# A change to a kernel

A Trainium2 kernel in Tile for eight cores. Each change is traced through the code before it is run; then its result is given, and at the end why.

## The inputs

From the reference program:

~~~python
kernel_name = 'mk_cond_resid_d1_seqx_r4_ac04f9'
~~~

The reference program's inputs, by name, type and shape, before any split over the cores:

~~~text
x: bfloat16 [32, 64, 1024]
cond_512: bfloat16 [32, 128]
L0_cond_weights: bfloat16 [4, 64, 64, 3]
L0_cond_biases: bfloat16 [4, 64]
L0_cond_mod_w: bfloat16 [4, 64, 128]
L0_cond_mod_b: bfloat16 [4, 64]
~~~

## The kernel

This version passes the check below.

~~~python
from contextlib import ExitStack
import concourse.bass as bass
from concourse import mybir
from concourse.libnrt import (
    PhysicalAddress,
    get_dma_mask_from_physical,
    logical_to_physical_core_id,
)
F32 = mybir.dt.float32
BF16 = mybir.dt.bfloat16
ACT = mybir.ActivationFunctionType
OP = mybir.AluOpType
E = mybir.EngineType
L = 1024
PAD = 3
EPS = 1e-8 * 64 * 9
CK = [1.0, 6.0, 15.0, 20.0, 15.0, 6.0, 1.0]
CHUNKS = [(256, 256), (512, 256), (768, 256), (0, 256)]
PIECES = [(252, 516), (516, 772), (772, 1024), (0, 252)]
GROUPS = [(1, 3), (3, 6), (6, 8)]
def input_shard_spec():
    ax = ("core_a", "core_b", "hbm")
    return {"x": (ax, None, None), "cond_512": (ax, None)}
def kernel(tc, ins, outs):
    nc = tc.nc
    x, style = ins["x"], ins["cond_512"]
    w, bias = ins["L0_cond_weights"], ins["L0_cond_biases"]
    mw, mb = ins["L0_cond_mod_w"], ins["L0_cond_mod_b"]
    out = outs[0]
    pe, dve, act, pool = nc.tensor, nc.vector, nc.scalar, nc.gpsimd
    H = (slice(0, 64), slice(64, 128))
    with tc.sbuf_pool(name="sb", bufs=1) as sb, tc.psum_pool(name="ps", bufs=1) as ps:
        n_bank, sent = [0], [0]
        def bank(shape, tag):
            n_bank[0] += 1
            return ps.tile(shape, F32, name=f"bk{n_bank[0]}", tag=tag, bufs=1)
        T = lambda shape, dt, name: sb.tile(shape, dt, name=name)
        zero = T([128, 64], BF16, "zero")
        STY = T([4, 128], BF16, "STY")
        MB = T([128, 64], BF16, "MB")
        BI = T([64, 64], BF16, "BI")
        warm = T([128, 1], F32, "warm")
        eps = T([128, 1], F32, "eps")
        mw_sb = T([128, 2, 128], BF16, "mw_sb")
        w_sb = T([128, 4, 192], BF16, "w_sb")
        X = T([128, 2, L], BF16, "X")
        ident = T([128, 128], BF16, "ident")
        I2 = T([128, 64], BF16, "I2")
        CI = T([128, 7, 64], BF16, "CI")
        Y = T([128, 2, L + 2 * PAD], BF16, "Y")
        Ye = T([128, 2, 16], BF16, "Ye")
        Z = T([128, 2, 20], F32, "Z")
        Y2 = T([128, 2, 16], BF16, "Y2")
        Y3 = T([128, 2, 16], F32, "Y3")
        Rcv = [T([128, 7, 2, wd], BF16, f"rcv{j}") for j, (_, wd) in enumerate(CHUNKS)]
        O = [T([128, 2, wd], BF16, f"O{j}") for j, (_, wd) in enumerate(CHUNKS)]
        styT = T([128, 2, 2, 2], BF16, "styT")
        sty8 = styT[:].rearrange("p h a t -> p (h a t)")
        mwT = T([128, 4, 64], BF16, "mwT")
        WT = T([128, 4, 3, 64], BF16, "WT")
        SQ = T([64, 4, 3, 64], BF16, "SQ")
        s2q = T([64, 4, 8], BF16, "s2q")
        s16 = T([128, 4, 4], F32, "s16")
        s_all = T([64, 4, 8], F32, "s_all")
        sq = T([128, 4, 8], F32, "sq")
        dp = T([128, 4, 8], F32, "dp")
        DPOS = {2: 0, 0: 1, 1: 2, 3: 3}
        d16 = lambda l: dp[:, DPOS[l]]
        mbT = T([128, 4], F32, "mbT")
        W1s = T([128, 2, 3, 64], BF16, "W1s")
        B0 = T([128, 2, 3, 64], BF16, "B0")
        V = T([128, 2, 5, 64], BF16, "V")
        W2c = T([128, 9, 64], BF16, "W2c")
        G = T([128, 2, 7, 64], BF16, "G")
        e23 = T([128, 2], F32, "e23")
        dd = T([128, 2], F32, "dd")
        db = T([128, 2], F32, "db")
        eb0 = T([128, 2, 2], F32, "eb0")
        es = T([128, 2, 2], F32, "es")
        eb = T([128, 2, 2], F32, "eb")
        sv = T([64, 8], BF16, "sv")
        v3 = T([64, 8], F32, "v3")
        v3b = T([64, 8], BF16, "v3b")
        bt = T([128, 2], F32, "bt")
        btt = T([128, 2], F32, "btt")
        XB = T([128, 2, L], F32, "XB")
        XE = T([128, 2, 2, 2], F32, "XE")
        XBe = T([128, 2, 2, 5], BF16, "XBe")
        wv = w[:, :, :, :].rearrange("l o c k -> o l (c k)")
        xv = x[:, :, :].rearrange("(t h) c l -> t (h c) l", h=2)
        wk = lambda rows, l, k: w_sb[rows, l - rows.start // 64].rearrange("p (c k) -> p k c", k=3)[:, k]
        flat = lambda ap: ap.rearrange("p a b c -> p (a b c)")
        with ExitStack() as stack:
            stack.enter_context(tc.manual_schedule(engines={E.PE, E.DVE, E.Activation, E.Pool, E.SP}))
            S = bank([128, 256], "S")
            pdv = S[:, 64:96].rearrange("p (l n) -> p l n", l=4)
            p_b = S[:, 96:104]
            p_b2 = S[:, 104:106]
            E1 = bank([128, 256], "E1")
            psv = E1[:, 0:32].rearrange("p (l n) -> p l n", l=4)
            p_st = E1[:, 32:40].rearrange("p (a h t) -> p a h t", a=2, h=2)
            ez = [b[:, 140:180].rearrange("p (t s n) -> p t s n", t=2, s=2) for b in (S, E1)]
            e3 = [b[:, 180:204].rearrange("p (t s n) -> p t s n", t=2, s=2) for b in (S, E1)]
            e4 = [b[:, 204:208].rearrange("p (s n) -> p s n", s=2) for b in (S, E1)]
            def smm(dst, lhsT, rhs, start=False, stop=True):
                pe.matmul(dst, lhsT, rhs, start=start, stop=stop, skip_group_check=True)
            def mm2(dst, lhsT, rhs, **kw):
                for c in range(2):
                    pe.matmul(dst[H[c]], lhsT, rhs, **kw)
            def fill(dst, n, cols):
                for _ in range(n):
                    mm2(dst[:, 0:cols], zero[:], zero[:, 0:1].to_broadcast([128, cols]), start=True, stop=True)
            def fill4(p0, p1, cols):
                for r in range(2):
                    for c in range(2):
                        pe.matmul(
                            (p0, p1)[r][H[c], 0:cols], zero[H[r]], zero[H[r], 0:1].to_broadcast([64, cols]),
                            start=True, stop=True,
                        )
            dve.memset(zero[:], 0.0)
            dve.memset(MB[:], 0.0)
            dve.memset(eps[:], EPS)
            dve.memset(BI[:], 0.0)
            nc.sync.dma_start(
                out=mw_sb[:], in_=mw[:, :, :].rearrange("l c s -> (l c) s").rearrange("(p a) s -> p a s", a=2)
            )
            nc.scalar.dma_start(out=w_sb[0:64, 2:3], in_=wv[:, 2:3])
            nc.gpsimd.dma_start(out=STY[:], in_=style[:, :])
            nc.sync.dma_start(out=MB[0:4], in_=mb[:, :])
            nc.gpsimd.dma_start(out=w_sb[0:64, 3:4], in_=wv[:, 3:4])
            w01 = wv[:, 0:2]
            w01 = bass.AP(w01.tensor, w01.offset, [[64 * 192, 2]] + [list(d) for d in w01.ap])
            nc.sync.dma_start(out=w_sb[:, 0:2], in_=w01)
            nc.sync.dma_start(out=BI[0:4], in_=bias[:, :])
            nc.sync.dma_start(out=X[:, 0], in_=xv[0])
            nc.sync.dma_start(out=X[:, 1], in_=xv[1])
            act.activation(warm[:], zero[:, 0:1], ACT.Sqrt)
            pool.memset(ident[:], 0.0)
            pool.affine_select(
                out=ident[:], in_=ident[:], compare_op=OP.not_equal, fill=1.0,
                base=0, pattern=[[-1, 128]], channel_multiplier=1,
            )
            cc = stack.enter_context(
                tc.collective(
                    replica_groups=[list(range(8))], shared_outs=[r[:] for r in Rcv], sems=7 * (len(CHUNKS) + 1) + 1
                )
            )
            for ap in (Ye[:], Z[:], Y2[:], Y3[:], Y[:, :, 0:PAD], Y[:, :, L + PAD :]):
                pool.memset(ap, 0.0)
            dve.tensor_tensor(I2[:], ident[:, 0:64], ident[:, 64:128], op=OP.add)
            fill(bank([128, 512], "E0"), 8, 256)
            p_mw = [bank([128, 128], t) for t in ("b0", "b4")]
            for a in range(2):
                pe.matmul(p_mw[a][:], mw_sb[:, a], ident[:], start=True, stop=True)
            pe.matmul(p_st[:, 0], STY[:], ident[0:4, 0:4], start=True, stop=True)
            pe.matmul(p_st[:, 1], STY[:], ident[0:4, 0:4].rearrange("p (t h) -> p h t", t=2), start=True, stop=True)
            mwv = mwT[:].rearrange("p l c -> p (l c)").rearrange("p (q a) -> p a q", a=2)
            act.copy(mwv[:, 1], p_mw[1][:])
            dve.tensor_copy(mwv[:, 0], p_mw[0][:])
            dve.tensor_copy(styT[:].rearrange("p h a t -> p a h t"), p_st)
            for k in range(7):
                dve.tensor_scalar(CI[:, k], I2[:], CK[k] / 32.0, None, op0=OP.mult)
            p_w2, p_w3m = bank([128, 3, 64], "b1"), bank([128, 256], "b2")
            p_w3, p_mb = p_w3m[:, 0:192].rearrange("p (k o) -> p k o", k=3), p_w3m[:, 192:196]
            p_w01 = bank([128, 2, 3, 64], "b3")
            p_wt = {0: p_w01[:, 0], 1: p_w01[:, 1], 2: p_w2[:], 3: p_w3}
            def w_transpose(l):
                for k in range(3):
                    mm2(p_wt[l][:, k], wk(H[0], l, k), ident[0:64, 0:64], start=True, stop=True)
            w_transpose(2)
            for i, l in enumerate((2, 3, 1, 0)):
                smm(psv[H[0], l], mwT[:, l], sty8, start=(i == 0), stop=False)
                smm(psv[H[1], l, 0:4], mwT[:, l], sty8[:, 4:8], start=(i == 0), stop=False)
            for c in range(2):
                smm(psv[H[c]], MB[:], ident[:, 0:4].unsqueeze(2).to_broadcast([128, 4, 8]))
            w_transpose(3)
            for c in range(2):
                smm(p_mb[H[c]], BI[:], ident[0:64, 0:4], start=True)
            w_transpose(0)
            act.activation(SQ[:, 2], p_wt[2][0:64], ACT.Square)
            act.activation(s2q[:], psv[0:64], ACT.Square)
            dve.tensor_copy(WT[:, 3], p_wt[3])
            dve.tensor_copy(s16[:], psv[:, :, 0:4])
            dve.tensor_copy(s_all[:], psv[0:64])
            dve.tensor_copy(mbT[:], p_mb)
            pool.tensor_tensor(SQ[:, 3], WT[0:64, 3], WT[0:64, 3], op=OP.mult)
            pool.tensor_tensor(e23[:], s16[:, 2, 2:4], s16[:, 1, 2:4], op=OP.mult)
            def demod(l):
                i = DPOS[l]
                own = s2q[:, l, 4:8]
                own = bass.AP(own.tensor, own.offset, [list(own.ap[0]), [0, 2], [1, 4]])
                for k in range(3):
                    smm(pdv[H[0], i], SQ[:, l, k], s2q[:, l], start=(l == 2 and k == 0), stop=(k == 2))
                    smm(
                        pdv[H[1], i].rearrange("p (a n) -> p a n", a=2), SQ[:, l, k], own,
                        start=(l == 2 and k == 0), stop=(k == 2),
                    )
            def root(i0, i1):
                act.activation(sq[:, i0:i1], pdv[:, i0:i1], ACT.Sqrt, bias=eps[:])
            def recip(i0, i1):
                dve.reciprocal(dp[:, i0:i1], sq[:, i0:i1])
            demod(2)
            w_transpose(1)
            root(0, 1)
            act.activation(SQ[:, 0:2], p_w01[0:64], ACT.Square)
            recip(0, 1)
            for t in range(2):
                dve.tensor_scalar(
                    B0[:, t], WT[:, 3], s16[:, 3, t : t + 1], d16(2)[:, t : t + 1], op0=OP.mult, op1=OP.mult
                )
            for t in range(2):
                act.activation(W1s[:, t], p_wt[0], ACT.Copy, scale=s16[:, 0, 2 + t : 3 + t])
            act.copy(WT[:, 2], p_wt[2])
            pA = bank([128, 5, 64], "b4")
            pB = bank([128, 4, 64], "E0")
            for i, t in enumerate((2, 0, 1)):
                for up in (0, 1):
                    par = (up + t) % 2
                    Ks = list(range(par, 7, 2))
                    pos = (Ks[0] - t + 2 - up) // 2
                    for c in range(2):
                        pe.matmul(
                            (pA, pB)[up][H[c], pos : pos + len(Ks)], wk(H[up], 1, t), CI[H[up], par:7:2],
                            start=(i == 0), stop=(i == 2), skip_group_check=True,
                        )
            fill4(bank([128, 512], "b0"), E1, 256)
            demod(0)
            demod(1)
            root(1, 3)
            dve.tensor_copy(W2c[:, 0:5], pA[:])
            act.copy(W2c[:, 5:9], pB[:])
            recip(1, 3)
            pool.tensor_scalar(sv[:], s_all[:, 2], mbT[0:64, 1:2], None, op0=OP.mult)
            pV = [bank([128, 5, 64], t) for t in ("b0", "b2")]
            for t3 in range(3):
                for r in range(2):
                    for c in range(2):
                        pe.matmul(
                            pV[r][H[c], t3 : t3 + 3], wk(H[r], 2, t3), B0[H[r], c],
                            start=(t3 == 0), stop=(t3 == 2), skip_group_check=True,
                        )
            def v_evac(s0):
                dve.tensor_scalar(V[:, 0, s0:5:2], pV[0][:, s0:5:2], e23[:, 0:1], None, op0=OP.mult)
                act.activation(V[:, 1, s0:5:2], pV[1][:, s0:5:2], ACT.Copy, scale=e23[:, 1:2])
            v_evac(0)
            v_evac(1)
            dve.tensor_tensor(dd[:], d16(0)[:, 0:2], d16(1)[:, 0:2], op=OP.mult)
            dve.tensor_scalar(db[:], d16(1)[:, 0:2], mbT[:, 0:1], None, op0=OP.mult)
            def conv1_taps(j, p, qs):
                c0, c1 = PIECES[j]
                for q in qs:
                    lo, hi = max(c0, -q), min(c1, L - q)
                    for r in range(2):
                        for c in range(2):
                            pe.matmul(
                                p[r][H[c], lo - c0 : hi - c0], W1s[H[r], c, q + 1], X[H[r], c, lo + q : hi + q],
                                start=(q == 0), stop=(q == 1), skip_group_check=True,
                            )
            def conv1(j, tags, qs=(0, -1, 1)):
                p = [bank([128, 512], t) for t in tags]
                conv1_taps(j, p, qs)
                return p
            def conv1_out(j, p):
                c0, c1 = PIECES[j]
                src = [p[r][:, 0 : c1 - c0] for r in range(2)]
                dst = [Y[:, r, PAD + c0 : PAD + c1] for r in range(2)]
                dve.tensor_scalar(dst[0], src[0], dd[:, 0:1], db[:, 0:1], op0=OP.mult, op1=OP.add)
                act.activation(dst[1], src[1], ACT.Identity, scale=dd[:, 1:2], bias=db[:, 1:2])
            pc = conv1(0, ("b1", "b3"))
            demod(3)
            root(3, 4)
            recip(3, 4)
            conv1_out(0, pc)
            pG = [bank([128, 7, 64], t) for t in ("b4", "E0")]
            us = [-2, 0, 2, 4, 6, -1, 1, 3, 5]
            for i, u in enumerate(us):
                s0 = u % 2
                ns = 3 if s0 == 0 else 2
                q0 = (s0 + u - 4) // 2 + 3
                for r in range(2):
                    for c in range(2):
                        pe.matmul(
                            pG[r][H[c], q0 : q0 + ns], W2c[H[r], i], V[H[r], c, s0:5:2],
                            start=(i == 0), stop=(i == 8), skip_group_check=True,
                        )
                if i == 5:
                    for k in range(3):
                        smm(p_b[0:64], WT[0:64, 2, k], sv[:], stop=(k == 2))
            dve.scalar_tensor_tensor(v3[:], p_b[0:64], 2.0, d16(2)[0:64], op0=OP.mult, op1=OP.mult)
            dve.scalar_tensor_tensor(v3b[:], v3[:], mbT[0:64, 2:3], s_all[:, 3], op0=OP.add, op1=OP.mult)
            pc1 = conv1(1, ("b0", "b2"))
            for k in range(3):
                for c in range(2):
                    smm(p_b2[H[c]], WT[0:64, 3, k], v3b[:, 4 * c + 2 : 4 * c + 4], stop=(k == 2))
            for qs in (slice(2, 4), slice(0, 2), slice(4, 7)):
                dve.tensor_copy(G[:, 0, qs], pG[0][:, qs])
                act.copy(G[:, 1, qs], pG[1][:, qs])
            dve.tensor_tensor(bt[:], p_b2, d16(3)[:, 2:4], op=OP.mult)
            dve.tensor_scalar(btt[:], bt[:], mbT[:, 3:4], None, op0=OP.add)
            def xb(j, t, eng):
                a, b = CHUNKS[j][0], sum(CHUNKS[j])
                if eng is act:
                    act.activation(XB[:, t, a:b], X[:, t, a:b], ACT.Identity, bias=btt[:, t : t + 1])
                else:
                    eng.tensor_scalar(XB[:, t, a:b], X[:, t, a:b], btt[:, t : t + 1], None, op0=OP.add)
            xe_src = X[:].rearrange("p t (a b) -> p t a b", b=2)[:, :, 0:512:511]
            pool.tensor_scalar(XE[:], xe_src, mbT[:, 3:4], None, op0=OP.add)
            for i, l in enumerate((1, 2)):
                pool.tensor_scalar(eb0[:, i], s16[:, l + 1, 0:2], (0.25, 0.125)[i], None, op0=OP.mult)
                pool.tensor_tensor(
                    es[:, i], eb0[:, i], s16[:, 1, 0:2] if i == 0 else d16(2)[:, 0:2], op=OP.mult
                )
                pool.tensor_scalar(eb[:, i], eb0[:, i], mbT[:, l : l + 1], None, op0=OP.mult)
            conv1_out(1, pc1)
            xb(0, 0, act)
            xb(0, 1, act)
            def main(j, tags):
                c0, wd = CHUNKS[j]
                p = [bank([128, wd], t) for t in tags]
                for i, q in enumerate((3, 2, 0, 1, 4, 5, 6)):
                    for r in range(2):
                        for c in range(2):
                            pe.matmul(
                                p[r][H[c]], G[H[r], c, q], Y[H[r], c, c0 + q : c0 + q + wd],
                                start=(i == 0), stop=(i == 6),
                            )
                return p
            def finish(j, p, ts=(0, 1)):
                c0, wd = CHUNKS[j]
                lo, hi = (2 if c0 == 0 else 0), (wd - 2 if c0 + wd == L else wd)
                for r in ts:
                    dve.scalar_tensor_tensor(
                        O[j][:, r, lo:hi], p[r][:, lo:hi], d16(3)[:, 2 + r : 3 + r], XB[:, r, c0 + lo : c0 + hi],
                        op0=OP.mult, op1=OP.add,
                    )
            def send(j, t0=0, t1=2, last=False):
                sems = cc.sems[7 * sent[0] : 7 * sent[0] + 7]
                sent[0] += 1
                for arm in tc.SwitchCoreId([E.Pool], n=256):
                    rank = arm.logical % 8
                    node = arm.node_id_4
                    phys = [logical_to_physical_core_id(arm.logical - rank + i, node) for i in range(8)]
                    if rank:
                        mask = get_dma_mask_from_physical(phys[rank], phys[0])
                        pa = PhysicalAddress.from_phys(phys[0], node_id=node)
                        cc.remote_dma(
                            Rcv[j][:, rank - 1, t0:t1], O[j][:, t0:t1], remote_sem=sems[rank - 1],
                            pid=pa.pnc, routing_id=pa.rid,
                            dma_engine_mask=mask, local_sem=cc.sems[-1],
                        )
                        if last:
                            cc.wait_inc(
                                cc.sems[-1], sent[0] * mask.bit_count(),
                                acquire_for_writing=[o[:] for o in O], block_collective=True,
                            )
                    else:
                        cc.wait_entry_barrier(synchronizes=[Rcv[j][:, :, t0:t1]])
                        for s in range(7):
                            n = get_dma_mask_from_physical(phys[s + 1], phys[0]).bit_count()
                            cc.wait_inc(sems[s], n, acquire=[Rcv[j][:, s, t0:t1]])
            ov = out[:, :, :].rearrange("(q h) c l -> (h c) q l", h=2)
            pid, pid_act = nc.sync.partition_id(), nc.scalar.partition_id()
            def store(j, r0, r1, t0=0, t1=2, on_act=False):
                c0, wd = CHUNKS[j]
                if r0 == 0:
                    dst, src = ov[:, t0:t1, c0 : c0 + wd], O[j][:, t0:t1]
                elif t1 - t0 == 2:
                    dst = ov[:, 2 * r0 : 2 * r1, c0 : c0 + wd]
                    src = Rcv[j][:, r0 - 1 : r1 - 1].rearrange("p r t c -> p (r t) c")
                else:
                    dst = ov[:, 2 * r0 + t0 : 2 * r1 : 2, c0 : c0 + wd]
                    src = Rcv[j][:, r0 - 1 : r1 - 1, t0]
                if r0 == 0 or on_act:
                    nc.scalar.dma_start(out=dst, in_=src, cond=(pid_act == 0))
                else:
                    nc.sync.dma_start(out=dst, in_=src, cond=(pid == 0))
            def scale_edge(dst, src, i, n):
                for r in range(2):
                    for t in range(2):
                        d_ = sides(dst[:, t : t + 1])[H[r], 0]
                        s_, sc, bi = src[r][H[r], t, :, 0:n], es[H[r], i, t : t + 1], eb[H[r], i, t : t + 1]
                        if r:
                            act.activation(d_, s_, ACT.Identity, scale=sc, bias=bi)
                        else:
                            dve.tensor_scalar(d_, s_, sc, bi, op0=OP.mult, op1=OP.add)
            def blur(dst, src4, n, nm):
                a = T([128, 2, 2, n], F32, nm + "a")
                b = T([128, 2, 2, n], F32, nm + "b")
                pool.tensor_tensor(a[:], src4[:, :, :, 1 : 1 + n], src4[:, :, :, 2 : 2 + n], op=OP.add)
                pool.tensor_tensor(b[:], src4[:, :, :, 0:n], src4[:, :, :, 3 : 3 + n], op=OP.add)
                pool.tensor_scalar(flat(a[:]), flat(a[:]), 3.0, None, op0=OP.mult)
                pool.tensor_tensor(dst, a[:], b[:], op=OP.add)
            sides = lambda ap: ap.rearrange("p t (s e) -> p t s e", s=2)
            p0 = main(0, ("b1", "b3"))
            ec = [b[:, 112:124] for b in (S, E1)]
            for i, q in enumerate((0, -1, 1)):
                n, o_ = (6, 0) if q == 0 else (5, (1 - q) // 2)
                for r in range(2):
                    for c in range(2):
                        src = X[H[r], c, o_ + q : o_ + q + n]
                        src = bass.AP(src.tensor, src.offset, [list(src.ap[0]), [1018, 2], [1, n]])
                        smm(
                            ec[r][H[c]].rearrange("p (s n) -> p s n", s=2)[:, :, o_ : o_ + n], W1s[H[r], c, q + 1],
                            src, stop=(i == 2),
                        )
            for t in range(2):
                finish(0, p0, (t,))
                send(0, t, t + 1)
            dve.tensor_scalar(Ye[:, 0, 1:13], ec[0], dd[:, 0:1], db[:, 0:1], op0=OP.mult, op1=OP.add)
            act.activation(Ye[:, 1, 1:13], ec[1], ACT.Identity, scale=dd[:, 1:2], bias=db[:, 1:2])
            xb(1, 0, act)
            xb(1, 1, act)
            store(0, 0, 1)
            p1 = main(1, ("b4", "E0"))
            for r in range(2):
                for k, o_, n, a in ((0, 0, 5, 1), (2, 0, 5, 0), (1, 1, 4, 1)):
                    pe.matmul(
                        ez[r][H[r], :, :, o_ : o_ + 2 * n - 1 : 2], wk(H[r], 1, k), sides(Ye[:])[H[r], :, :, a : a + n],
                        start=(r == 1 and k == 0), stop=(k == 1), skip_group_check=True,
                    )
            pc = conv1(2, ("b0", "b2"))
            scale_edge(Z[:, :, 1:19], ez, 0, 9)
            finish(1, p1)
            blur(sides(Y2[:, :, 1:15]), sides(Z[:]), 7, "b2")
            send(1)
            conv1_out(2, pc)
            pc = conv1(3, ("b1", "b3"))
            conv1_out(3, pc)
            store(1, 0, 1)
            for r in range(2):
                for k in range(3):
                    pe.matmul(
                        e3[r][H[r]], WT[H[r], 2, k], sides(Y2[:])[H[r], :, :, k : k + 6],
                        start=False, stop=(k == 2), skip_group_check=True,
                    )
            p2 = main(2, ("b0", "b2"))
            scale_edge(Y3[:, :, 2:14], e3, 1, 6)
            xb(2, 0, act)
            xb(2, 1, act)
            blur(XBe[:], sides(Y3[:]), 5, "b3")
            p3 = main(3, ("b4", "E0"))
            finish(2, p2)
            xb(3, 0, act)
            xb(3, 1, act)
            for k in range(3):
                for r in range(2):
                    for c in range(2):
                        pe.matmul(
                            e4[r][H[c]], WT[H[r], 3, k], XBe[H[r], c, :, k : k + 3 : 2],
                            start=(r == 1 and k == 0), stop=(k == 2), skip_group_check=True,
                        )
            def edge_out(sd, j, a):
                for r in range(2):
                    dve.scalar_tensor_tensor(
                        O[j][:, r, a : a + 2], e4[r][:, sd], d16(3)[:, 2 + r : 3 + r], XE[:, r, sd],
                        op0=OP.mult, op1=OP.add,
                    )
            edge_out(1, 2, 254)
            send(2)
            store(2, 0, 1)
            edge_out(0, 3, 0)
            finish(3, p3)
            send(3, last=True)
            store(3, 0, 1)
            for t in range(2):
                for g in ((1, 3), (3, 6), (6, 8)) if t == 0 else ((1, 4), (4, 8)):
                    store(0, *g, t, t + 1)
            for j in range(1, len(CHUNKS)):
                for g in GROUPS:
                    store(j, *g)
~~~

## The check

Each version is built for the chip and then run in the instruction-level simulator with its race detector on. The run must end, and the outputs must be finite and agree with the reference within bounds. A version can fail by a data race, a semaphore race, a deadlock, NaN or inf, wrong values, a read of memory that it has not written, or a refusal by the build. The simulator fills memory that was never written with NaN and refuses most reads of bytes that still belong to an earlier tile. Tile gives a tile its slot at its first write; tiles of one tag take their slots in the order in which the code first writes them, while other ready work may be reordered; a deadlock over slots is found when the kernel is built.

## Change 1, to the kernel above

~~~diff
--- before.py
+++ after.py
@@ -81,7 +81,6 @@
         sv = T([64, 8], BF16, "sv")
         v3 = T([64, 8], F32, "v3")
         v3b = T([64, 8], BF16, "v3b")
-        bt = T([128, 2], F32, "bt")
         btt = T([128, 2], F32, "btt")
         XB = T([128, 2, L], F32, "XB")
         XE = T([128, 2, 2, 2], F32, "XE")
@@ -96,7 +95,7 @@
             pdv = S[:, 64:96].rearrange("p (l n) -> p l n", l=4)
             p_b = S[:, 96:104]
             p_b2 = S[:, 104:106]
-            E1 = bank([128, 256], "E1")
+            E1 = bank([128, 512], "E1")
             psv = E1[:, 0:32].rearrange("p (l n) -> p l n", l=4)
             p_st = E1[:, 32:40].rearrange("p (a h t) -> p a h t", a=2, h=2)
             ez = [b[:, 140:180].rearrange("p (t s n) -> p t s n", t=2, s=2) for b in (S, E1)]
@@ -148,12 +147,15 @@
             for ap in (Ye[:], Z[:], Y2[:], Y3[:], Y[:, :, 0:PAD], Y[:, :, L + PAD :]):
                 pool.memset(ap, 0.0)
             dve.tensor_tensor(I2[:], ident[:, 0:64], ident[:, 64:128], op=OP.add)
-            fill(bank([128, 512], "E0"), 8, 256)
+            FB = bank([128, 512], "E0")
+            fill(FB, 8, 256)
             p_mw = [bank([128, 128], t) for t in ("b0", "b4")]
             for a in range(2):
                 pe.matmul(p_mw[a][:], mw_sb[:, a], ident[:], start=True, stop=True)
+            fill(FB, 1, 128)
             pe.matmul(p_st[:, 0], STY[:], ident[0:4, 0:4], start=True, stop=True)
             pe.matmul(p_st[:, 1], STY[:], ident[0:4, 0:4].rearrange("p (t h) -> p h t", t=2), start=True, stop=True)
+            fill4(FB, S, 192)
             mwv = mwT[:].rearrange("p l c -> p (l c)").rearrange("p (q a) -> p a q", a=2)
             act.copy(mwv[:, 1], p_mw[1][:])
             dve.tensor_copy(mwv[:, 0], p_mw[0][:])
@@ -164,9 +166,10 @@
             p_w3, p_mb = p_w3m[:, 0:192].rearrange("p (k o) -> p k o", k=3), p_w3m[:, 192:196]
             p_w01 = bank([128, 2, 3, 64], "b3")
             p_wt = {0: p_w01[:, 0], 1: p_w01[:, 1], 2: p_w2[:], 3: p_w3}
-            def w_transpose(l):
+            def w_transpose(l, spare=True):
                 for k in range(3):
                     mm2(p_wt[l][:, k], wk(H[0], l, k), ident[0:64, 0:64], start=True, stop=True)
+                    mm2((FB, S)[spare][:, 0:64], zero[H[1]], zero[H[1], 0:64], start=True, stop=True)
             w_transpose(2)
             for i, l in enumerate((2, 3, 1, 0)):
                 smm(psv[H[0], l], mwT[:, l], sty8, start=(i == 0), stop=False)
@@ -174,15 +177,12 @@
             for c in range(2):
                 smm(psv[H[c]], MB[:], ident[:, 0:4].unsqueeze(2).to_broadcast([128, 4, 8]))
             w_transpose(3)
-            for c in range(2):
-                smm(p_mb[H[c]], BI[:], ident[0:64, 0:4], start=True)
-            w_transpose(0)
             act.activation(SQ[:, 2], p_wt[2][0:64], ACT.Square)
             act.activation(s2q[:], psv[0:64], ACT.Square)
+            dve.tensor_copy(WT[:, 2], p_wt[2])
             dve.tensor_copy(WT[:, 3], p_wt[3])
             dve.tensor_copy(s16[:], psv[:, :, 0:4])
             dve.tensor_copy(s_all[:], psv[0:64])
-            dve.tensor_copy(mbT[:], p_mb)
             pool.tensor_tensor(SQ[:, 3], WT[0:64, 3], WT[0:64, 3], op=OP.mult)
             pool.tensor_tensor(e23[:], s16[:, 2, 2:4], s16[:, 1, 2:4], op=OP.mult)
             def demod(l):
@@ -199,10 +199,15 @@
                 act.activation(sq[:, i0:i1], pdv[:, i0:i1], ACT.Sqrt, bias=eps[:])
             def recip(i0, i1):
                 dve.reciprocal(dp[:, i0:i1], sq[:, i0:i1])
+            fill4(FB, S, 128)
             demod(2)
-            w_transpose(1)
+            w_transpose(0, False)
+            w_transpose(1, False)
+            for c in range(2):
+                smm(p_mb[H[c]], BI[:], ident[0:64, 0:4], start=True)
             root(0, 1)
             act.activation(SQ[:, 0:2], p_w01[0:64], ACT.Square)
+            dve.tensor_copy(mbT[:], p_mb)
             recip(0, 1)
             for t in range(2):
                 dve.tensor_scalar(
@@ -210,7 +215,6 @@
                 )
             for t in range(2):
                 act.activation(W1s[:, t], p_wt[0], ACT.Copy, scale=s16[:, 0, 2 + t : 3 + t])
-            act.copy(WT[:, 2], p_wt[2])
             pA = bank([128, 5, 64], "b4")
             pB = bank([128, 4, 64], "E0")
             for i, t in enumerate((2, 0, 1)):
@@ -223,13 +227,11 @@
                             (pA, pB)[up][H[c], pos : pos + len(Ks)], wk(H[up], 1, t), CI[H[up], par:7:2],
                             start=(i == 0), stop=(i == 2), skip_group_check=True,
                         )
-            fill4(bank([128, 512], "b0"), E1, 256)
             demod(0)
             demod(1)
-            root(1, 3)
+            demod(3)
+            root(1, 4)
             dve.tensor_copy(W2c[:, 0:5], pA[:])
-            act.copy(W2c[:, 5:9], pB[:])
-            recip(1, 3)
             pool.tensor_scalar(sv[:], s_all[:, 2], mbT[0:64, 1:2], None, op0=OP.mult)
             pV = [bank([128, 5, 64], t) for t in ("b0", "b2")]
             for t3 in range(3):
@@ -243,7 +245,9 @@
                 dve.tensor_scalar(V[:, 0, s0:5:2], pV[0][:, s0:5:2], e23[:, 0:1], None, op0=OP.mult)
                 act.activation(V[:, 1, s0:5:2], pV[1][:, s0:5:2], ACT.Copy, scale=e23[:, 1:2])
             v_evac(0)
+            recip(1, 4)
             v_evac(1)
+            act.copy(W2c[:, 5:9], pB[:])
             dve.tensor_tensor(dd[:], d16(0)[:, 0:2], d16(1)[:, 0:2], op=OP.mult)
             dve.tensor_scalar(db[:], d16(1)[:, 0:2], mbT[:, 0:1], None, op0=OP.mult)
             def conv1_taps(j, p, qs):
@@ -267,11 +271,7 @@
                 dve.tensor_scalar(dst[0], src[0], dd[:, 0:1], db[:, 0:1], op0=OP.mult, op1=OP.add)
                 act.activation(dst[1], src[1], ACT.Identity, scale=dd[:, 1:2], bias=db[:, 1:2])
             pc = conv1(0, ("b1", "b3"))
-            demod(3)
-            root(3, 4)
-            recip(3, 4)
-            conv1_out(0, pc)
-            pG = [bank([128, 7, 64], t) for t in ("b4", "E0")]
+            pG = [bank([128, 7, 64], "b4"), E1[:, 0:448].rearrange("p (q o) -> p q o", q=7)]
             us = [-2, 0, 2, 4, 6, -1, 1, 3, 5]
             for i, u in enumerate(us):
                 s0 = u % 2
@@ -283,20 +283,26 @@
                             pG[r][H[c], q0 : q0 + ns], W2c[H[r], i], V[H[r], c, s0:5:2],
                             start=(i == 0), stop=(i == 8), skip_group_check=True,
                         )
-                if i == 5:
+                if i == 2:
                     for k in range(3):
                         smm(p_b[0:64], WT[0:64, 2, k], sv[:], stop=(k == 2))
             dve.scalar_tensor_tensor(v3[:], p_b[0:64], 2.0, d16(2)[0:64], op0=OP.mult, op1=OP.mult)
             dve.scalar_tensor_tensor(v3b[:], v3[:], mbT[0:64, 2:3], s_all[:, 3], op0=OP.add, op1=OP.mult)
-            pc1 = conv1(1, ("b0", "b2"))
+            conv1_out(0, pc)
+            pc1 = conv1(1, ("b0", "b2"), (0,))
             for k in range(3):
                 for c in range(2):
                     smm(p_b2[H[c]], WT[0:64, 3, k], v3b[:, 4 * c + 2 : 4 * c + 4], stop=(k == 2))
+            conv1_taps(1, pc1, (-1, 1))
             for qs in (slice(2, 4), slice(0, 2), slice(4, 7)):
+                if qs.start == 4:
+                    for t in range(2):
+                        dve.tensor_scalar(
+                            btt[:, t : t + 1], p_b2[:, t : t + 1], d16(3)[:, 2 + t : 3 + t], mbT[:, 3:4],
+                            op0=OP.mult, op1=OP.add,
+                        )
                 dve.tensor_copy(G[:, 0, qs], pG[0][:, qs])
                 act.copy(G[:, 1, qs], pG[1][:, qs])
-            dve.tensor_tensor(bt[:], p_b2, d16(3)[:, 2:4], op=OP.mult)
-            dve.tensor_scalar(btt[:], bt[:], mbT[:, 3:4], None, op0=OP.add)
             def xb(j, t, eng):
                 a, b = CHUNKS[j][0], sum(CHUNKS[j])
                 if eng is act:
@@ -311,9 +317,9 @@
                     es[:, i], eb0[:, i], s16[:, 1, 0:2] if i == 0 else d16(2)[:, 0:2], op=OP.mult
                 )
                 pool.tensor_scalar(eb[:, i], eb0[:, i], mbT[:, l : l + 1], None, op0=OP.mult)
+            xb(0, 0, act)
             conv1_out(1, pc1)
-            xb(0, 0, act)
-            xb(0, 1, act)
+            xb(0, 1, dve)
             def main(j, tags):
                 c0, wd = CHUNKS[j]
                 p = [bank([128, wd], t) for t in tags]
@@ -401,7 +407,7 @@
                         src = bass.AP(src.tensor, src.offset, [list(src.ap[0]), [1018, 2], [1, n]])
                         smm(
                             ec[r][H[c]].rearrange("p (s n) -> p s n", s=2)[:, :, o_ : o_ + n], W1s[H[r], c, q + 1],
-                            src, stop=(i == 2),
+                            src, start=(i == 0), stop=(i == 2),
                         )
             for t in range(2):
                 finish(0, p0, (t,))
~~~

### Trace

1. The diff in order:
   - `bt` goes away.
   - Bank E1 grows from 256 to 512 fp32 columns.
   - The tag-E0 fill tile gets the name `FB`, and zero matmuls are added into `FB` and S.
   - `w_transpose` gains a zero pair into S or `FB`.
   - The `p_mb` matmuls, the `mbT` copy and the `WT[:, 2]` copy move, and so do `w_transpose(0)` and `(1)`.
   - The b0/E1 `fill4` is removed.
   - `demod(3)` joins `root(1, 4)` and `recip(1, 4)`.
   - The `W2c[:, 5:9]` copy moves.
   - `pG[1]` moves from tag E0 to `E1[:, 0:448]`.
   - `p_b` is issued at `i == 2`.
   - `conv1_out(0)` moves, and `conv1(1)` is split around `p_b2`.
   - `btt` becomes a fused scalar op per column.
   - `xb(0, 1)` goes to DVE.
   - `ec` gains `start=(i == 0)`.

2. Space. The tags are S, E1, E0, b0, b1, b2, b3 and b4, eight in all. E1 at 512 fp32 is 2048 bytes, exactly one bank, and 448 columns fit inside it. SBUF shrinks.

3. Slots. Can `FB` block `pB = bank([128, 4, 64], "E0")`? The last accessor of `FB` is the zero pair of `w_transpose(1, False)` on PE, before the first write of `pB`. Nobody reads `FB`. With `pG[1]` gone from E0, the next E0 tile is `p1[1]`, after `act.copy(W2c[:, 5:9], pB[:])`. Tag b0 now goes from `p_mw[0]` straight to `pV[0]`; the copy of `p_mw[0]` is early. Tag b2 goes from `p_w3m` to `pV[1]`; its last reader is the moved `mbT` copy, ahead of DVE's `v_evac`. No slot cycle is present.

4. Written-bits of S. Do the zero fills spoil later groups that never use `start`? The fills touch columns 0:192, then 0:64 in `w_transpose(2)` and `(3)`, then 0:128. `demod(2)` follows, with `start=(l == 2 and k == 0)` on both halves, so all bits of S are cleared on partitions 0-127. `(FB, S)[spare]` with `spare=False` selects `FB` for the two transposes after `demod(2)`. Positions 1, 2 and 3 of `pdv` then overwrite at k=0 and add at k=1, 2. `p_b` at 96:104 and `p_b2` at 104:106 find clear bits and overwrite. This matches the PSUM page of the Trainium skill: without `first_mm`, a clear bit means overwrite.

5. Written-bits of E1. The old `fill4` left zeros with set bits there, and `ec` accumulated on zeros. Now `pG[1]` leaves nonzero data with set bits in 0:448, which covers `ec` at 112:124, `ez` at 140:180, `e3` at 180:204 and `e4` at 204:208.
   - `ec`, i=0: q=0, n=6, o_=0, covering all 12 columns, with `start=True` for each r and c. Bits of both halves of both banks are cleared and the columns overwritten. Trips i=1 (o_=1) and i=2 (o_=0) add five columns per side.
   - `ez[1]` at k=0 has `start`; `ez[0]` has none, but S was just cleared. Even columns overwrite at k=0 and add at k=2; odd columns overwrite at k=1.
   - `e3[r][H[r]]` finds clear bits in S and E1, so k=0 overwrites.
   - `e4[0]` finds clear bits; `e4[1]` starts on k=0 for both halves, after `e3` ended on PE.

   The stale-sum suspicion ends at the new `start=(i == 0)`.

6. `pG[1]` itself. At i=0, u=-2: s0=0, ns=3, q0=0, with `start`, clearing E1. At i=5, u=-1: s0=1, ns=2, q0=(1-1-4)//2+3=1. At i=8, u=5: s0=1, q0=4. Before it, E1 held `psv` and `p_st`, all read into `s16`, `s_all`, `s2q` and `styT` earlier; those are overlapping tile accesses that Tile orders. `ec` is written after the `act.copy(G[:, 1, qs], ...)` reads, also an overlap in the same tile.

7. Moved producers.
   - `mbT` is written before `sv`, `db`, `v3b` and `btt` read it.
   - `p_mb` with `start` clears bits of b2, but `p_wt[3]` is finished and keeps its data; `WT[:, 3]` was copied in an earlier DVE line.
   - `root(1, 4)` reads `pdv[:, 1:4]` after `demod(0)`, `(1)` and `(3)`; `DPOS` maps these to 1, 2 and 3.
   - `recip(1, 4)` precedes `dd`, `db` and `btt`, the first readers.
   - `SQ[:, 3]` comes from Pool, well before.
   - `WT[:, 2]` is written on DVE before the `p_b` matmuls; `W2c[:, 5:9]` precedes the `pG` trip i=5.

8. Order cycles. PE at i=2 waits for `sv` (Pool), which waits for `mbT` (DVE), which waits for `p_mb` (PE, earlier). `p_b2` waits for `v3b`, which DVE issues before `conv1_out(0)`. `btt` on DVE comes just before the third G copy and waits for `p_b2`, which precedes the remaining `conv1(1)` taps. `main(0)` needs that copy but is later on PE. All edges run forward.

9. New operands. `btt` has one PSUM input `p_b2[:, t : t + 1]` and two fp32 [128, 1] SBUF scalars, which is legal for DVE. `xb(0, 1, dve)` takes the `eng.tensor_scalar` branch. The fill operands `zero[H[1], 0:64]` lie inside the [128, 64] tile, memset first.

10. Row tiles sharing a bank. `fill4(FB, S, 128)` ends with two writes to S from `zero[H[1]]`, rows 64-127. The next PE line, `demod(2)`, writes S from `SQ` on rows 0-63. Can the two overlap? The PSUM page of the Trainium skill says different row tiles may not write one bank at the same time, and Tile gives two PE writes queue order only. The TensorE page says matmuls start and end in program order, yet different row groups may overlap. `demod(2)` does wait for ACT's `SQ[:, 2]` and `s2q`, but those can already be done, so this wait does not separate the writes. The same mix occurs in `FB`, rows 0-63 in `fill4` and rows 64-127 in `w_transpose(0, False)`, with eight matmuls between. Values in program order are right, because `demod(2)` starts its group afresh. This stays open as a possible bank conflict on the chip; whether the race detector counts PE against PE is not settled by the code.

11. Weighing. Data, bits, slots and order all close. The riskiest new access for a pass is the E1 reuse, closed by `src, start=(i == 0), stop=(i == 2),`. The remaining threat is the row-tile mix in S, a bank conflict if it is reported. A pass is the likelier forecast, with a data race as the alternative.

Verdict before the run: it passes the check (chance of passing: 66 in 100).

### Result

The version failed with a data race.

~~~text
concourse.bass_interp.WorkerRaceCondition: Worker process crashed during simulation: 1 (exit code 1), 2 (exit code 1), 3 (exit code 1), 4 (exit code 1), 5 (exit code 1), 6 (exit code 1), 7 (exit code 1), 8 (exit code 1)
Worker 1 raised bass_rust.PsumBankConflict: PSUM bank conflict (core 0): PE WRITE(bk1_155) and the earlier PE WRITE(bk1_155) both use PSUM bank 0, partitions 0-31, and nothing orders them: the earlier instruction is PE instruction #126 and engine PE is only synchronized with PE instructions through #96. PSUM collision: two Tensor Engine matmuls from different row tiles (stationary operands at SBUF partitions 64 and 0, tiling mode 64x64) write the same PSUM bank quadrant (partitions 0-63 and 0-63) without ordering. The PE array runs different row tiles of one tiling mode concurrently; on trn2 t [cut]
Prior Instruction I-271 :  PE Matmult out=[dt.float32@bk1_155_set:[[256, 64], [1, 128]]] in=[dt.bfloat16@zero_100_set+4096:[[64, 64], [0, 128]], dt.bfloat16@zero_100_set+4096:[[64, 64], [1, 64]]] start_tensor_calc=True stop_tensor_calc=True tile_size=(64, 64) tile_position=(64, 0) ldweights=False  layer=timed_kernel
Current Instruction I-273 :  PE Matmult wait:S[Activation_88]>=4 out=[dt.float32@bk1_155_set+64:[[256, 64], [1, 8]]] in=[dt.bfloat16@s2q_129_set+16:[[32, 64], [1, 8]], dt.bfloat16@SQ_128_set+384:[[768, 64], [1, 64]]] start_tensor_calc=True stop_tensor_calc=False tile_size=(64, 64) tile_position=(0, 0) ldweights=False  layer=timed_kernel
Prior Instruction Traceback:
File "kernel.py", line 202, in kernel
fill4(FB, S, 128)
File "kernel.py", line 115, in fill4
pe.matmul(
~~~

## Trying a fix

Step 10 found it: PE #126, S filled from partition 64 by `fill4(FB, S, 128)`, is unordered with `demod(2)` from partition 0; PE is synchronized through #96. `FB` mixes rows likewise. S must stay on rows 0-63; `FB` on 64-127.

~~~diff
--- before.py
+++ after.py
@@ -156,5 +156,5 @@
             pe.matmul(p_st[:, 0], STY[:], ident[0:4, 0:4], start=True, stop=True)
             pe.matmul(p_st[:, 1], STY[:], ident[0:4, 0:4].rearrange("p (t h) -> p h t", t=2), start=True, stop=True)
-            fill4(FB, S, 192)
+            fill4(S, FB, 192)
             mwv = mwT[:].rearrange("p l c -> p (l c)").rearrange("p (q a) -> p a q", a=2)
             act.copy(mwv[:, 1], p_mw[1][:])
@@ -167,5 +167,5 @@
             p_w01 = bank([128, 2, 3, 64], "b3")
             p_wt = {0: p_w01[:, 0], 1: p_w01[:, 1], 2: p_w2[:], 3: p_w3}
-            def w_transpose(l, spare=True):
+            def w_transpose(l, spare=False):
                 for k in range(3):
                     mm2(p_wt[l][:, k], wk(H[0], l, k), ident[0:64, 0:64], start=True, stop=True)
@@ -200,5 +200,5 @@
             def recip(i0, i1):
                 dve.reciprocal(dp[:, i0:i1], sq[:, i0:i1])
-            fill4(FB, S, 128)
+            fill4(S, FB, 128)
             demod(2)
             w_transpose(0, False)
~~~

In the 64x64 mode S is now written only from rows 0-63, and tag E0 only from rows 64-127, `pB` included. Fill counts, columns and space are unchanged, and `demod(2)` still clears S. The first 64-row write to `FB` now follows 128-row fills from another tiling mode, which the message does not name as a conflict. That and a fault hidden later, around the E1 reuse, are the remaining risks. Chance of passing: 80 in 100.

The patched version passed the check.

The pass bears out the pair in S. It does not test the `FB` swap apart from the rest, and the patched version was not run on a chip. The patch cures the fault: the row tiles now match, with no wait added. It gives up the zero pairs that `w_transpose(2)` and `w_transpose(3)` sent to S. These now go to `FB`, and the `spare` argument stays without a call that picks S.

## Why change 1 failed

The deciding rule stands in the message and on the PSUM page of the Trainium skill: different row tiles of one tiling mode may not write one bank quadrant without ordering, and queue order does not supply it. Before the change no zero matmul went to S, so its 64-row writes all came from rows 0-63.

A chip would be at risk too: the page records error 1004, or silently wrong sums, for two such writes that overlap.

The trace in hindsight. Step 10 found the pair and cited the rule, then left open "whether the race detector counts PE against PE". Step 11 forecast a pass over that, although the cited page makes this pair unsafe and the check runs with a race detector. Its line "Data, bits, slots and order all close" is false: the order of the two row tiles in S had not closed. The printed code sufficed: `(p0, p1)[r]` gives S row tile 64, and `SQ` has 64 partitions from 0.

Step 10's second suspicion, in `FB`, is a pair of the same kind, though the message does not name it. Ten matmuls lie between the two `FB` pairs: two into S, six of `demod(2)` and two of the transpose. Step 10's eight leaves out the two into S. Matmuls in between are no ordering. The patched version gives `FB` only rows 64-127 in `fill4` and `w_transpose`, so that mix is gone.

Step 4 treated the S fills as a question of written-bits alone and never asked for their row tiles.

To carry over. When zero-filling matmuls with 64-row operands are added to a live PSUM bank, list the stationary start partition and the output partitions of each PE write to that bank, however many matmuls lie between; two different row tiles of one tiling mode that write the same quadrant of the bank are a conflict unless a wait or an explicit drain orders them, whatever the queue order.
